# A change to a kernel

A Trainium2 kernel in raw Bass. Each change is traced through the code before it is run; then its result is given, and at the end why.

## The inputs

From the reference program:

~~~python
kernel_name = 'mk_vit_tower_cls_d2_tok_img1024_r4_108501'
~~~

The reference program's inputs, by name, type and shape:

~~~text
x: float32 [8, 1, 512, 256]
cls_tok: float32 [1, 1, 256]
L0_tok_w_qkv: float32 [768, 256]
L0_tok_b_qkv: float32 [768]
L0_tok_w_out: float32 [256, 256]
L0_tok_b_out: float32 [256]
L0_attn_W_alpha_w: float32 [256, 256]
L0_attn_W_alpha_b: float32 [256]
L0_attn_W_B_w: float32 [256, 256]
L0_attn_W_B_b: float32 [256]
L0_attn_W_C_w: float32 [256, 256]
L0_attn_W_C_b: float32 [256]
L0_attn_D_param: float32 [256]
L0_attn_ln_w: float32 [256]
L0_attn_ln_b: float32 [256]
L0_ffn_w1: float32 [1024, 256]
L0_ffn_conv_w: float32 [1024, 1, 3]
L0_ffn_conv_b: float32 [1024]
L0_ffn_w2: float32 [256, 1024]
L1_attn_W_in: float32 [1024, 256]
L1_attn_conv_w: float32 [512, 1, 4]
L1_attn_conv_b: float32 [512]
L1_attn_A_log: float32 [512, 16]
L1_attn_W_dt: float32 [512, 64]
L1_attn_b_dt: float32 [512]
L1_attn_W_B: float32 [16, 256]
L1_attn_W_C: float32 [16, 256]
L1_attn_W_out: float32 [256, 512]
L1_ffn_w_gate: float32 [1024, 256]
L1_ffn_w_up: float32 [1024, 256]
L1_ffn_w_down: float32 [256, 1024]
~~~

## The kernel

This version passes the check below. Parts that the changes do not touch are left out, as marked.

~~~python
from collections import namedtuple
from contextlib import ExitStack
import numpy as np
import concourse.bass as bass
from concourse import mybir
F32 = mybir.dt.float32
BF16 = mybir.dt.bfloat16
ALU = mybir.AluOpType
ACT = mybir.ActivationFunctionType
AX_X = mybir.AxisListType.X
B, S, D = 8, 512, 256
T = S + 1
P = 128
# ... lines 14 to 20 left out
DI, NS, DTR = 512, 16, 64
DT = DI // P
PAIR = 2
# ... lines 24 to 59 left out
GU_ORDER = ["G0", "G1"] + [n for c in range(HT - 2) for n in (f"G{c + 2}", f"U{c}")] + [f"U{HT - 2}", f"U{HT - 1}"]
# ... lines 61 to 69 left out
def plan_fills():
# ... lines 71 to 104 left out
    order.append(("first", 0))
# ... lines 106 to 162 left out
Ahead = namedtuple("Ahead", "full high rest mid low stacked")
def build(nc, x, w, scratch, out):
    with ExitStack() as ctx:
# ... lines 166 to 168 left out
        def signal(name):
            signals.append(ctx.enter_context(nc.semaphore(name)))
            return signals[-1]
# ... lines 172 to 186 left out
        first = sb("first", [P, PAIR, 32])
        b0 = sb("b0", [P, PAIR, NS, DT])
        wy0 = sb("wy0", [P, PAIR * KT])
        dx0 = sb("dx0", [P, PAIR, DT]); y0 = sb("y0", [P, DT, PAIR])
# ... lines 191 to 205 left out
        mid = sb("mid", [P, PAIR * 4 * DT * T])
# ... lines 207 to 210 left out
        mb = mid[:, 0:H * S].bitcast(BF16)
# ... lines 212 to 218 left out
        vaug = mid[:, H * S:H * S + PAIR * QT * H * 32].rearrange("p (b k h e) -> p b k h e", b=PAIR, k=QT, h=H)
        spare_v = [mid[:, H * S + n * S:H * S + n * S + S] for n in range(4)]
# ... lines 221 to 245 left out
        def mid2(p, n):
            o = p * 4 * DT * T + n * KT * T
            return mid[:, o:o + KT * T].rearrange("p (c t) -> p c t", c=KT)
        def mid1(p, n):
            o = p * 4 * DT * T + n * T
            return mid[:, o:o + T]
        def mid4(p, n):
            o = p * 4 * DT * T + n * DT * T
            return mid[:, o:o + DT * T].rearrange("p (c t) -> p c t", c=DT)
        def mid_bf(p, n, c):
            o = p * 4 * DT * T + n * KT * T
            return mid[:, o:o + c * T // 2 + c % 2].bitcast(BF16)[:, 0:c * T].rearrange("p (c t) -> p c t", c=c)
# ... lines 258 to 326 left out
        setup_pool = ctx.enter_context(nc.semaphore("setup_pool"))
        setup_dve = ctx.enter_context(nc.semaphore("setup_dve"))
        setup_act = ctx.enter_context(nc.semaphore("setup_act"))
        stored = ctx.enter_context(nc.semaphore("stored"))
        x_in = [ctx.enter_context(nc.semaphore(f"x_in{p}")) for p in range(PAIR)]
        at_first = Ahead(*[ctx.enter_context(nc.semaphore(f"at_first_{n}")) for n in Ahead._fields])
        n_ln, n_q = 5 * PAIR, 4 * PAIR
        full = [signal(f"slot{k}_full") for k in range(4)]
        qk_high = signal("qk_high")
        qk_rest = signal("qk_rest")
        ahead = Ahead(*[signal(f"ahead_{n}") for n in Ahead._fields])
        qk_mid = signal("qk_mid")
        qk_low = signal("qk_low")
        v_ready = signal("v_ready")
        pads = signal("pads")
        parts_stored = signal("parts_stored")
        stacked0 = [signal(f"stacked0{j}") for j in range(NG)]
        stacked1 = [signal(f"stacked1{j}") for j in range(NG)]
        unit_full = signal("unit_full")
        unit_free = signal("unit_free")
        nm_done = signal("nm_done")
        nm_stacked = signal("nm_stacked")
        st_full = signal("st_full")
        probs_ready = signal("probs_ready")
        pv_done = signal("pv_done")
        o_copied = signal("o_copied")
        l_shuffled = signal("l_shuffled")
        l_inverse = signal("l_inverse")
        o_steps = signal("o_steps")
        o_normed = signal("o_normed")
        l_steps = signal("l_steps")
        cls_ready = signal("cls_ready")
        ln_centered = signal("ln_centered")
        ln_squared = signal("ln_squared")
        ln_rstd = signal("ln_rstd")
        ln_normed = signal("ln_normed")
        affine = signal("affine")
        alpha_ready = signal("alpha_ready")
        u_ready = signal("u_ready")
        l0_scanned = signal("l0_scanned")
        h1_part = signal("h1_part")
        h1_ready = signal("h1_ready")
        absmax_part = signal("absmax_part")
        token_max = signal("token_max")
        rows_copied = signal("rows_copied")
        q_scale = signal("q_scale")
        q_scaled = signal("q_scaled")
        pool_scaled = signal("pool_scaled")
        q_first = signal("q_first")
        q_lifted = signal("q_lifted")
        q_ready = signal("q_ready")
        f_copied = signal("f_copied")
        f_pool = signal("f_pool")
        f_dve = signal("f_dve")
        f_mid = signal("f_mid")
        f_tap1 = signal("f_tap1")
        f_tap2 = signal("f_tap2")
        f_silu = signal("f_silu")
        res_scaled = signal("res_scaled")
        h_ready = signal("h_ready")
        m_tap0 = signal("m_tap0")
        m_tap = signal("m_tap")
        m_silu = signal("m_silu")
        z_silu = signal("z_silu")
        bc_split = signal("bc_split")
        sp_pre = signal("sp_pre")
        sp_act = signal("sp_act")
        sp_round = signal("sp_round")
        sp_sum = signal("sp_sum")
        dt_ready = signal("dt_ready")
        dtx_ready = signal("dtx_ready")
        b_spread = signal("b_spread")
        c_spread = signal("c_spread")
        bc_first = signal("bc_first")
        first_copied = signal("first_copied")
        first_state = signal("first_state")
        b_turned = signal("b_turned")
        dtx_full = signal("dtx_full")
        dtx_turned = signal("dtx_turned")
        diagonals = signal("diagonals")
        bx_full = signal("bx_full")
        decay = signal("decay")
        c_copied = signal("c_copied")
        b_used = signal("b_used")
        b_copied = signal("b_copied")
        b_pool = signal("b_pool")
        tail_pool = signal("tail_pool")
        tail_dve = signal("tail_dve")
        y_tail = signal("y_tail")
        scanned = signal("scanned")
        hc_ready = signal("hc_ready")
        y_summed = signal("y_summed")
        gated = signal("gated")
        w_full = signal("w_full")
        w_copied = signal("w_copied")
        w_first_full = signal("w_first_full")
        w_first = signal("w_first")
        h3_ready = signal("h3_ready")
        g_copied = signal("g_copied")
        g_pool = signal("g_pool")
        g_dve = signal("g_dve")
        g_silu = signal("g_silu")
        prod = signal("prod")
        prod_abs = signal("prod_abs")
        prod_max = signal("prod_max")
        half_max = signal("half_max")
        taps_ready = signal("taps_ready")
        raw_n = KT * HID
        raws = [big[:, o:o + raw_n] for o in (0, raw_n, 2 * W8, 2 * W8 + raw_n, 2 * W8 + 2 * raw_n)]
        CLAMPED = [8 + 5 + 2 + n for n in (3, 5, 7, 9, 10)]
        raw_w = [(w1, "w1"), (w2, "w2"), (wg, "wg"), (wu, "wu"), (wd, "wd")]
        qk_weights = [(wq, "wq"), (wk, "wk")]
        n_qk = len(qk_weights) + 1
        plain = [(wv, "wv"), (wo, "wo"), (wa, "wa"), (wB, "wB"), (wC, "wC"), (wx, "wx"),
                 (wz, "wz"), (wbc, "wbc"), (wout, "wout")]
        n_plain = len(plain) + 2
        wtot = psum[:, 2 * (1 - NEXT[0] % 2) * BANK:2 * (1 - NEXT[0] % 2) * BANK + 8]
        def heads_of(part, j):
            o = j % 2 * (P // 2)
            return scratch[part, j // 2, o:o + P // 2].rearrange("(d h) q -> d h q", d=HD)
        def col(name, k=0):
            return vec[:, VEC[name] + k:VEC[name] + k + 1]
        def q_of(q, p):
            return q * PAIR + p + 1
        def ln_of(q, p):
            return q_of(max(q - 1, 0), p)
        numbers = [sig.num for sig in signals]
        signal_range = range(min(numbers), max(numbers) + 1)
        def q_step(q, p, n):
            return PAIR * sum(Q_STEPS[:q]) + p * Q_STEPS[q] + n
        def q_inverse(q, p):
            return q_step(q, p, 4 if q == 3 else 2)
        readers = {}
        for p in range(PAIR):
            for q in (0, 2, 3, 4):
                readers[f"mean{q}", p] = (ln_centered, ln_of(q, p))
                readers[f"var{q}", p] = (ln_rstd, 2 * PAIR * max(q, 1) + (2 * p if q == 4 else p) + 1)
            for q in range(4):
                readers[f"T{q}", p] = (token_max, 2 * q_of(q, p))
                readers[f"I{q}", p] = (rows_copied, 2 * q_of(q, p) - 1)
                readers[f"S{q}", p] = (rows_copied, 2 * q_of(q, p))
# ... lines 468 to 475 left out
            for c in range(HT):
# ... lines 477 to 479 left out
                readers[f"G{c}", p] = (g_copied if c in POOL_G else g_dve, tile_count(POOL_G, p, c))
# ... lines 481 to 490 left out
        readers["first", 0] = (b_turned, 1)
# ... lines 492 to 502 left out
        def _(sp):
# ... lines 504 to 524 left out
            def stack_first(sems):
                for part, made in enumerate((sems.high, sems.mid, sems.low)):
# ... lines 527 to 532 left out
            def turn(i, last):
# ... lines 534 to 548 left out
                def stack_rest(j):
                    if j == NG // 2:
                        sp.wait_ge(at_first.mid, 4)
# ... lines 552 to 587 left out
        def _(pe):
# ... lines 589 to 600 left out
            def turn_products(i, last):
# ... lines 602 to 660 left out
                def token_rows(q, pairs=range(PAIR)):
                    for p in pairs:
                        if f"I{q}_{p}" in WARM:
                            warm(f"I{q}", p, WARM[f"I{q}_{p}"])
                        for name, which, step in (("I", 2, q_inverse(q, p)), ("S", 3, q_step(q, p, Q_STEPS[q]))):
# ... lines 666 to 668 left out
                            for c, (t0, n) in enumerate(CHUNKS):
                                mm = nc.tensor.matmul(o[:, t0:t0 + n], tok[0:n, p, which, c:c + 1].broadcast_to([n, P]),
# ... lines 671 to 809 left out
                        if s == CONV_LAG + PE_CONV[0]:
                            pe.wait_ge(taps_ready, 3 * len(PE_CONV) + 2 * PAIR)
                        pe.wait_ge(f_pool, tile_count(POOL_F, p, c))
                        convolve(p, c)
                for p in range(PAIR):
                    token_maxima(1, (p,))
                    token_rows(1, (p,))
                down_project(0, "g", w2)
                layer_norm(3, lambda p: hres[:, p])
                warm("d0", 0, WARM["LN3"])
                def step_products(p):
                    pe.wait_ge(ln_normed, q_of(3, p))
                    for c in range(DT):
                        fill(f"d{c}", p, [(wdt[:, c * P:(c + 1) * P], big_un(p)[:, 0])])
                def inputs(name, p):
                    wt, c = (wx if name[0] == "x" else wz), int(name[1])
                    fill(name, p, [(wt[:, k, c * P:(c + 1) * P], big_un(p)[:, k]) for k in range(KT)])
                step_products(0)
                for p in range(PAIR):
                    if p:
                        pe.wait_ge(ln_normed, q_of(3, p))
                    fill("bc", p, [(wbc[:, k], big_un(p)[:, k]) for k in range(KT)], rows=96)
                step_products(1)
                for c in range(DT):
                    inputs(f"x{c}", 0)
                slot_free("first", 0)
                pe.wait_ge(bc_first, 1)
                nc.tensor.matmul(flat_slot("first", 0)[:, 0:PAIR * 32], ones96[:, :],
                                 bc0[:, :, :].rearrange("p b r -> p (b r)"), start=True, stop=True)
                pe.wait_ge(bc_split, 6 * PAIR)
                for p in range(PAIR):
                    for q in range(QT):
                        o = PAIR * 32 + (QT * p + q) * NS
                        mm = nc.tensor.matmul(flat_slot("first", 0)[:, o:o + NS], bcp[:, p, 1 + q * P:1 + (q + 1) * P],
                                              sel[:, 0:NS], start=True, stop=True)
                mm.then_inc(full[FILLS["first", 0][0]], 1)
                for name, p in IN_ORDER:
                    inputs(name, p)
                pe.wait_ge(bc_split, 6 * PAIR)
                def spread_row(k, r, o):
                    return nc.tensor.matmul(o, sel[:, r:r + 1].broadcast_to([96, P]), bcp[:, k // NS, 1:T],
                                            start=True, stop=True)
                def spread_b(k):
                    if k:
                        pe.wait_ge(b_copied, k)
                    else:
                        pe.wait_ge(z_silu, LAST_Z)
                    spread_row(k, k % NS, b_psum).then_inc(b_spread, 1)
                def spread_c(k):
                    if k:
                        pe.wait_ge(c_copied, k)
                    else:
                        pe.wait_ge(w_first, 1)
                    if k and by_pe(k - 1):
                        pe.wait_ge(scanned, DT * k)
                    if k % NS == 2:
                        pe.wait_ge(dtx_turned, k // NS + 1)
                    spread_row(k, NS + k % NS, c_psum).then_inc(c_spread, 1)
                def add_y(k, c):
                    n = k % NS
                    if c == 0:
                        pe.wait_ge(hc_ready, k + 1)
                    if n == 0 and k:
                        pe.wait_ge(gated, c + 1)
                    mm = nc.tensor.matmul(y_psum[:, c], ident[:, :], st(1, k)[:, c], start=(n == 0), stop=(n == NS - 1))
                    if c == DT - 1:
                        mm.then_inc(y_summed, 1)
                def turn_dtx(p, k):
                    pe.wait_ge(c_copied, k + 1)
                    pe.wait_ge(dtx_ready, p + 1)
                    for q in range(QT):
                        mm = nc.tensor.transpose(c_parts[:, q], mid4(p, 3)[:, DT - 1, 1 + q * P:1 + (q + 1) * P],
                                                 ident[:, :])
                    mm.then_inc(dtx_full, 1)
                def multiply_b(k):
                    pe.wait_ge(c_copied, k + 1)
                    pe.wait_ge(diagonals, QT * (PE_STEPS.index(k) + 1))
                    for q in range(QT):
                        mm = nc.tensor.matmul(c_parts[:, q], dtx_t(k // NS)[:, q], diagonal(k)[:, q], start=True, stop=True)
                    mm.then_inc(bx_full, 1)
                def project_first():
                    pe.wait_ge(z_silu, DT * PAIR)
                    pe.wait_ge(first_state, PAIR + 6)
                    for c in range(KT):
                        for k in range(DT):
                            mm = nc.tensor.matmul(c_psum[:, PAIR * c:PAIR * c + PAIR], wout[:, k, c * P:(c + 1) * P],
                                                  y0[:, k, :], start=(k == 0), stop=(k == DT - 1))
                    mm.then_inc(w_first_full, 1)
                def project(o, p, c):
                    for k in range(DT):
                        mm = nc.tensor.matmul(o, wout[:, k, c * P:(c + 1) * P], mid4(p, 0)[:, k, 1:T],
                                              start=(k == 0), stop=(k == DT - 1))
                    return mm
                spread_b(0)
                project_first()
                spread_b(1)
                spread_c(0)
                for k in range(PAIR * NS):
                    if k + 2 < PAIR * NS:
                        spread_b(k + 2)
                    if k % NS == 1:
                        turn_dtx(k // NS, k)
                    if k >= PAIR * NS - 2:
                        c = k - (PAIR * NS - 2)
                        if c:
                            pe.wait_ge(w_copied, 1)
                        else:
                            pe.wait_ge(b_copied, NS * PAIR)
                            pe.wait_ge(gated, DT)
                        project(b_psum, 0, c).then_inc(w_full, 1)
                    if k:
                        add_y(k - 1, 0)
                    if k + 1 < PAIR * NS:
                        spread_c(k + 1)
                    if k:
                        add_y(k - 1, 1)
                        add_y(k - 1, 2)
                    if by_pe(k + 1):
                        multiply_b(k + 1)
                    if k:
                        add_y(k - 1, 3)
                for n, c in enumerate(TAIL_ORDER):
                    if c < TAIL_DVE:
                        pe.wait_ge(tail_pool, c + 1)
                    else:
                        pe.wait_ge(tail_dve, c - TAIL_DVE + 1)
                    nc.tensor.matmul(y_psum[:, c], ident[:, :], st(1, PAIR * NS - 1)[:, c], start=False,
                                     stop=True).then_inc(y_tail, 1)
                def mean4(p):
                    pe.wait_ge(h3_ready, 3 * p + 3)
                    fill("mean4", p, [(mean_w[:, :], hres[:, p, k]) for k in range(KT)])
                def variance4(p):
                    pe.wait_ge(ln_squared, ln_of(4, p))
                    fill("var4", p, [(mean_w[:, :], mid2(p, 2)[:, k]) for k in range(KT)])
                def project_last(c):
                    slot_free(f"w{c}", 1)
                    project(flat_slot(f"w{c}", 1), 1, c).then_inc(full[FILLS[f"w{c}", 1][0]], 1)
                pe.wait_ge(scanned, DT * NS * PAIR)
                mean4(0)
# ... lines 949 to 958 left out
                for p in range(PAIR):
                    for n, name in enumerate(GU_ORDER):
# ... lines 961 to 967 left out
                        wt, c = (wg if name[0] == "G" else wu), int(name[1])
# ... lines 969 to 999 left out
        def _(act):
# ... lines 1001 to 1012 left out
            def mid_ahead(sems, k):
                act.wait_ge(sems.rest, k + 1)
                run(parts[0][:, 1, QK_PLACE[k]], rest0[k], ACT.Copy).then_inc(sems.mid, 1)
            def turn_functions(i, last):
# ... lines 1017 to 1130 left out
                def step_inputs(p):
                    for c in range(DT):
                        wait_full(act, f"d{c}", p)
                        run(mid4(p, 2)[:, c], slot(f"d{c}", p), ACT.Identity, bias=col("bdt", c)).then_inc(sp_pre, 1)
                def absolute(p):
                    act.wait_ge(sp_pre, DT * (p + 1))
                    run(mid4(p, 3), mid4(p, 2), ACT.Abs).then_inc(sp_act, 1)
                def exponential(p):
                    act.wait_ge(sp_act, 3 * p + 1)
                    run(mid4(p, 3), mid4(p, 3), ACT.Exp, scale=-1.0).then_inc(sp_act, 1)
                def logarithm(p):
                    act.wait_ge(sp_act, 3 * p + 2)
                    run(big4(p, 0), mid4(p, 3), ACT.Ln, bias=1.0).then_inc(sp_act, 1)
                def first_tap(p, c):
                    wait_full(act, f"x{c}", p)
                    run(mid4(p, 0)[:, c], slot(f"x{c}", p), ACT.Identity, bias=col("mb", c),
                                  scale=col("mw", 4 * c + 3)).then_inc(m_tap0, 1)
                def silu(p, c):
                    act.wait_ge(m_tap, 3 * (DT * p + c) + 3)
                    run(mid4(p, 0)[:, c], mid4(p, 0)[:, c], ACT.Silu).then_inc(m_silu, 1)
                def silu_z(p, c):
                    wait_full(act, f"z{c}", p)
                    run(mid4(p, 1)[:, c], slot(f"z{c}", p), ACT.Silu).then_inc(z_silu, 1)
# ... lines 1154 to 1164 left out
                wait_full(act, "first", 0)
                run(first[:, :, :].rearrange("p b r -> p (b r)"), flat_slot("first", 0)[:, 0:PAIR * 32],
                    ACT.Copy).then_inc(first_copied, 1)
                run(b_t.rearrange("p b q n -> p (b q n)"),
                    flat_slot("first", 0)[:, PAIR * 32:PAIR * 32 + PAIR * QT * NS], ACT.Copy).then_inc(b_turned, 1)
# ... lines 1170 to 1191 left out
                act.wait_ge(dt_ready, PAIR)
# ... lines 1193 to 1206 left out
                for p in range(PAIR):
                    for n in range(NS):
                        k = NS * p + n
                        for c in range(DT):
# ... lines 1211 to 1220 left out
                            run(decays(j), mid4(p, 2)[:, c, 1:T], ACT.Exp,
# ... lines 1222 to 1252 left out
                for s in range(PAIR * HT + 5):
# ... lines 1254 to 1258 left out
                    if s < PAIR * HT and c in POOL_G:
                        wait_full(act, f"G{c}", p)
                        run(big8(p, 0)[:, c], slot(f"G{c}", p), ACT.Copy).then_inc(g_copied, 1)
# ... lines 1262 to 1305 left out
        def _(dve):
# ... lines 1307 to 1309 left out
            def over_channels(row, tiles=KT):
                return row.unsqueeze(1).broadcast_to([P, tiles, T])
# ... lines 1312 to 1340 left out
            def low_ahead(sems, k):
                dve.wait_ge(sems.mid, k + 1)
# ... lines 1343 to 1366 left out
            def turn_vectors(i, last):
# ... lines 1368 to 1456 left out
                def add_v(p, c):
                    wait_full(dve, f"v{c}", p)
                    V.tensor_tensor(vaug[:, p, 2 * c:2 * c + 2, :, 0:HD],
                                    flat_slot(f"v{c}", p).rearrange("p (t h e) -> p t h e", t=2, h=H),
                                    bv[:, :].rearrange("p (h e) -> p h e", h=H).unsqueeze(1).broadcast_to(
# ... lines 1462 to 1583 left out
                    if s == HT + 5:
                        dve.wait_ge(f_silu, HT)
                        half_max_of(0, 1)
                    if s == 2 * HT + 2:
                        dve.wait_ge(f_silu, HT + 4)
                        half_max_of(1, 0)
                scales(1, 0)
                dve.wait_ge(f_silu, HT * PAIR)
                half_max_of(1, 1)
                scale_tiles(1, 0)
                scales(1, 1)
                round_tiles(1, 0)
                scale_tiles(1, 1)
                round_tiles(1, 1)
                add_ffn(0, "g")
                layer_norm(3, lambda p: hres[:, p])
                def split_bc(p):
                    ps, dst = slot("bc", p, 96), bcp[:, p, 0:T]
                    r1, r2 = big_sq(p)[0:96, 0], big_sq(p)[0:96, 1]
                    wait_full(dve, "bc", p)
                    V.tensor_copy(dst, ps).then_inc(bc_split, 1)
                    dve.wait_ge(bc_split, 6 * p + 1)
                    V.tensor_tensor(r1, ps, dst, ALU.subtract).then_inc(bc_split, 1)
                    dve.wait_ge(bc_split, 6 * p + 2)
                    V.tensor_copy(dst[32:64], r1[32:64]).then_inc(bc_split, 1)
                    V.tensor_copy(dst[64:96], r1[64:96]).then_inc(bc_split, 1)
                    dve.wait_ge(bc_split, 6 * p + 4)
                    V.tensor_tensor(r2[64:96], r1[64:96], dst[64:96], ALU.subtract).then_inc(bc_split, 1)
                    dve.wait_ge(bc_split, 6 * p + 5)
                    V.tensor_copy(dst[64:96], r2[64:96]).then_inc(bc_split, 1)
                def round_up(p):
                    dve.wait_ge(sp_act, 3 * p + 2)
                    affine2(big4(p, 1), mid4(p, 3), 1.0, 1.0, ALU.add, ALU.subtract).then_inc(sp_round, 1)
                def taps(p, c):
                    k = DT * p + c
                    dve.wait_ge(m_tap0, k + 1)
                    xp, acc = slot(f"x{c}", p), mid4(p, 0)[:, c]
                    for n in range(1, 4):
                        if n > 1:
                            dve.wait_ge(m_tap, 3 * k + n - 1)
                        V.scalar_tensor_tensor(out=acc[:, n:T], in0=xp[:, 0:T - n], scalar=col("mw", 4 * c + 3 - n),
                                               in1=acc[:, n:T], op0=ALU.mult, op1=ALU.add).then_inc(m_tap, 1)
                def step_sizes(p):
                    flat = mid4(p, 2).rearrange("p c t -> p (c t)")
                    dve.wait_ge(sp_sum, 2 * p + 2)
                    V.scalar_tensor_tensor(out=flat, in0=flat, scalar=0.0,
                                                       in1=big4(p, 1).rearrange("p c t -> p (c t)"),
                                                       op0=ALU.max, op1=ALU.add).then_inc(dt_ready, 1)
                split_bc(0)
                split_bc(1)
                dve.wait_ge(bc_split, 6 * PAIR)
                V.tensor_tensor(bc0[:, :, :], sel[:, :].unsqueeze(1).broadcast_to([96, PAIR, 32]),
                                bcp[:, :, 0:1].broadcast_to([96, PAIR, 32]), ALU.mult).then_inc(bc_first, 1)
                round_up(0)
                for c in range(DT):
                    taps(0, c)
                step_sizes(0)
                round_up(1)
                for c in range(DT):
                    taps(1, c)
                dve.wait_ge(first_copied, 1)
                for p in range(PAIR):
                    V.tensor_tensor(bxc0[:, p], first[:, p, 0:NS], first[:, p, NS:2 * NS], ALU.mult).then_inc(
                        first_state, 1)
                dve.wait_ge(first_state, PAIR)
                V.tensor_reduce(s0[:, :], bxc0[:, :, :], AX_X, ALU.add).then_inc(first_state, 1)
                step_sizes(1)
# ... lines 1651 to 1666 stand in the diff
                        dve.wait_ge(hc_ready, k - 2)
                    m = b_dve(k)
                    dve.wait_ge(dtx_ready, k // NS + 1)
                    V.tensor_tensor(st(0, k)[:, 0:m], mid4(k // NS, 3)[:, 0:m, 1:T],
                                    b_psum.unsqueeze(1).broadcast_to([P, m, S]), ALU.mult).then_inc(b_used, 1)
                def gate(c):
                    dve.wait_ge(y_summed, NS)
                    V.tensor_tensor(mid4(0, 0)[:, c, 1:T], y_psum[:, c], mid4(0, 1)[:, c, 1:T],
                                    ALU.mult).then_inc(gated, 1)
                def add_first(p):
                    V.tensor_tensor(hres[:, p, :, 0], hres[:, p, :, 0],
                                    wy0[:, :].rearrange("p (c b) -> p b c", b=PAIR)[:, p], ALU.add).then_inc(
                        h3_ready, 1)
                def add_output(p, c, a):
                    V.tensor_tensor(hres[:, p, c, 1:T], hres[:, p, c, 1:T], a, ALU.add).then_inc(h3_ready, 1)
                def finish_scan():
                    k = PAIR * NS - 1
                    dve.wait_ge(c_copied, k + 1)
                    dve.wait_ge(y_summed, k - 1)
                    for c in range(TAIL_DVE, DT):
                        dve.wait_ge(scanned, DT * k + c + 1)
                        V.tensor_tensor(st(1, k)[:, c], st(0, k)[:, c], c_psum, ALU.mult).then_inc(tail_dve, 1)
                    dve.wait_ge(w_first, 1)
                    add_first(0)
                    dve.wait_ge(w_copied, 1)
                    add_output(0, 0, mid1(0, 10)[:, 1:T])
                    dve.wait_ge(w_full, 2)
                    add_output(0, 1, b_psum)
                    for n, c in enumerate(TAIL_ORDER):
                        dve.wait_ge(y_tail, n + 1)
# ... lines 1697 to 1702 stand in the diff
                                           in1=mid4(p, 1)[:, :, 0], op0=ALU.mult, op1=ALU.mult).then_inc(first_state, 1)
                dve.wait_ge(first_state, PAIR + 6)
                for k in range(PAIR * NS):
                    p, n = divmod(k, NS)
                    if k and k + 1 < PAIR * NS:
                        spread(k + 1)
                    dve.wait_ge(b_used, k + 1)
                    for c in range(DT):
                        dve.wait_ge(decay, DT * k + c + 1)
                        if c == b_dve(k):
                            dve.wait_ge(b_pool, k + 1)
                        bx = st(0, k)[:, c]
                        if c >= b_end(k):
                            dve.wait_ge(bx_full, PE_STEPS.index(k) + 1)
                            bx = c_psum
                        V.tensor_tensor_scan(st(0, k)[:, c], decays(DT * k + c), bx, b0[:, p, n, c:c + 1],
                                             ALU.mult, ALU.add).then_inc(scanned, 1)
                        if k == 0 and c == 1:
                            spread(1)
                        if k == NS + 1:
                            gate(c)
                finish_scan()
                def centre4(p):
                    wait_full(dve, "mean4", p)
                    V.tensor_tensor(mid2(p, 0), hres[:, p], over_channels(slot("mean4", p)), ALU.subtract).then_inc(
                        ln_centered, 1)
                def normalise4(p):
                    dve.wait_ge(ln_rstd, 8 * PAIR + 2 * p + 2)
                    V.tensor_tensor(mid2(p, 0), mid2(p, 0), over_channels(mid1(p, 14)), ALU.mult).then_inc(ln_normed, 1)
                    dve.wait_ge(ln_normed, q_of(4, p))
                    absmax(2, p, mid2(p, 0))
                centre4(0)
                add_first(1)
                wait_full(dve, "w0", 1)
                add_output(1, 0, flat_slot("w0", 1))
                normalise4(0)
                wait_full(dve, "w1", 1)
                add_output(1, 1, flat_slot("w1", 1))
                scales(2, 0)
                centre4(1)
                quantise(2, 0, mid2(0, 0), mid2(0, 2), mid_bf(0, 1, 2))
                normalise4(1)
                for s in range(PAIR * HT + 6):
                    if s == AT_T2:
                        scales(2, 1)
                    if s == AT_I2 + 1:
                        quantise(2, 1, mid2(1, 0), mid2(1, 2), mid_bf(1, 1, 2))
                    if s == AT_T3:
                        scales(3, 0)
                    p, c = divmod(s, HT)
                    if s < PAIR * HT and c not in POOL_G:
                        dve.wait_ge(rows_copied, 2 * q_of(2, p))
                        wait_full(dve, f"G{c}", p)
                        V.tensor_tensor(big8(p, 0)[:, c], slot(f"G{c}", p), mid1(p, 9), ALU.mult).then_inc(g_dve, 1)
                    p, c = divmod(s - 3, HT)
                    if 0 <= p < PAIR:
                        wait_full(dve, f"U{c}", p)
                        dve.wait_ge(g_silu, HT * p + c + 1)
                        V.tensor_tensor(big8(p, 1)[:, c], slot(f"U{c}", p), big8(p, 0)[:, c], ALU.mult).then_inc(
                            prod, 1)
                    p, c = divmod(s - 6, HT)
                    if 0 <= p < PAIR and c:
                        running_max(p, c)
                scale_tiles(3, 0)
                scales(3, 1)
                round_tiles(3, 0)
                if not last:
# ... lines 1770 to 1776 left out
                add_ffn(1, "y", (0,))
                if not last:
                    for k in range(2, 4):
                        low_ahead(ahead, k)
                add_ffn(1, "y", (1,))
                dve.wait_ge(h_ready, 4 * PAIR)
                dve.drain().then_inc(dve_done, 1)
            with dve.Fori(0, TURNS - 1) as i:
                turn_vectors(i, False)
            turn_vectors(TURNS - 1, True)
        @block.gpsimd
        def _(pool):
            G = nc.gpsimd
            G.memset(ident[:, :], 0.0).then_inc(setup_pool, 1)
            G.memset(sel[:, :], 0.0).then_inc(setup_pool, 1)
            pool.wait_ge(setup_pool, 2)
            G.affine_select(out=ident[:, :], in_=ident[:, :], compare_op=ALU.not_equal, fill=1.0, base=0,
                            pattern=[[-1, P]], channel_multiplier=1).then_inc(setup_pool, 1)
            for c in range(3):
                pool.wait_ge(setup_pool, 3 + c)
                G.affine_select(out=sel[:, :], in_=sel[:, :], compare_op=ALU.not_equal, fill=1.0, base=-32 * c,
                                pattern=[[-1, 32]], channel_multiplier=1).then_inc(setup_pool, 1)
            pool.wait_ge(setup_dve, SETUP_DVE)
            with pool.Fori(0, TURNS) as i:
                pool.wait_ge(turn_start, i + 1)
                pool.nop(nofuse=True)
                G.memset(stacks[ROWS_MAX:KROWS, :, 1].rearrange("p j h q -> p j (h q)"), 1.0).then_inc(pads, 1)
                pool.wait_ge(pads, 1)
                G.memset(vaug[:, :, :, :, HD:32].rearrange("p b k h e -> p (b k h) e"), 1.0).then_inc(pads, 1)
                for k, c in enumerate(QK_PLACE):
                    pool.wait_ge(qk_mid, k + 1)
                    G.tensor_tensor(parts[1][:, 2, c], qkf[:, c], parts[1][:, 1, c], ALU.subtract).then_inc(qk_low, 1)
                for g in range(DVE_NORM):
                    pool.wait_ge(l_inverse, 2 * g + 2)
                    r = normed(g)
                    G.tensor_tensor(lsum[:, :], lsum[:, :], r, ALU.mult).then_inc(o_steps, 1)
                    pool.wait_ge(o_steps, 3 * g + 1)
                    G.tensor_scalar(lsum[:, :], lsum[:, :], -1.0, 2.0, ALU.mult, ALU.add).then_inc(o_steps, 1)
                    G.tensor_tensor(r, osb[:, :], r, ALU.mult).then_inc(o_steps, 1)
                    pool.wait_ge(o_steps, 3 * g + 3)
                    G.tensor_tensor(r, r, lsum[:, :], ALU.mult).then_inc(o_normed, 1)
                for p in range(PAIR):
                    if p == 0:
                        pool.wait_ge(pv_done, NGRP)
                    G.memset(mid2(p, 3)[:, :, 0:1], 0.0).then_inc(pads, 1)
                pool.wait_ge(unit_full, UNITS["O", PAIR - 1, 1] + 1)
                for c in PE_CONV:
                    for k in range(3):
                        G.tensor_scalar(tap(c, k), ident[:, :], col("cw", 3 * c + k), 0.0, ALU.mult, ALU.add).then_inc(
                            taps_ready, 1)
                for p in range(PAIR):
                    for columns in pad_columns(p):
                        G.memset(columns, 0.0).then_inc(taps_ready, 1)
                for p in range(PAIR):
                    pool.wait_ge(rows_copied, 2 * q_of(0, p))
                    for c in POOL_F:
                        pool.wait_ge(f_copied, tile_count(POOL_F, p, c))
                        G.tensor_tensor(big8(p, 0)[:, c], big8(p, 0)[:, c], mid1(p, 9), ALU.mult).then_inc(f_pool, 1)
                for p in range(PAIR):
                    pool.wait_ge(rows_copied, 2 * q_of(1, p) - 1)
                    G.tensor_tensor(
                        big8(p, 0)[:, DVE_TILES:], big8(p, 1)[:, DVE_TILES:],
                        mid1(p, 8).unsqueeze(1).broadcast_to([P, HT - DVE_TILES, T]), ALU.mult).then_inc(pool_scaled, 1)
                for p in range(PAIR):
                    e, u1 = mid4(p, 3), big4(p, 1)
                    pool.wait_ge(sp_round, p + 1)
                    G.tensor_tensor(u1, e, u1, ALU.subtract).then_inc(sp_sum, 1)
# ... lines 1844 to 1850 stand in the diff
                def spread_pool(k):
                    m = b_dve(k)
                    if k >= 3:
                        pool.wait_ge(hc_ready, k - 2)
                    pool.wait_ge(b_copied, k + 1)
                    G.tensor_tensor(st(0, k)[:, m:b_end(k)], mid4(k // NS, 3)[:, m:b_end(k), 1:T],
                                    b_row(k).unsqueeze(1).broadcast_to([P, b_end(k) - m, S]), ALU.mult).then_inc(b_pool, 1)
                pool.wait_ge(dtx_ready, PAIR)
                spread_pool(0)
                spread_pool(1)
                for k in range(PAIR * NS - 1):
                    pool.wait_ge(scanned, DT * (k + 1))
                    pool.wait_ge(c_copied, k + 1)
                    if k >= 2:
                        pool.wait_ge(y_summed, k - 1)
                    G.tensor_tensor(st(1, k), st(0, k), c_row(k).unsqueeze(1).broadcast_to([P, DT, S]), ALU.mult).then_inc(
                        hc_ready, 1)
                    if k + 2 < PAIR * NS:
                        spread_pool(k + 2)
                k = PAIR * NS - 1
                pool.wait_ge(c_copied, k + 1)
                pool.wait_ge(y_summed, k - 1)
                for c in range(TAIL_DVE):
                    pool.wait_ge(scanned, DT * k + c + 1)
                    G.tensor_tensor(st(1, k)[:, c], st(0, k)[:, c], c_row(k), ALU.mult).then_inc(tail_pool, 1)
                for p in range(PAIR):
                    pool.wait_ge(rows_copied, 2 * q_of(2, p))
                    for c in POOL_G:
                        pool.wait_ge(g_copied, tile_count(POOL_G, p, c))
                        G.tensor_tensor(big8(p, 0)[:, c], big8(p, 0)[:, c], mid1(p, 9), ALU.mult).then_inc(g_pool, 1)
                for p in range(PAIR):
                    pool.wait_ge(rows_copied, 2 * q_of(3, p) - 1)
                    G.tensor_tensor(
                        big8(p, 0)[:, DVE_TILES:], big8(p, 1)[:, DVE_TILES:],
                        mid1(p, 8).unsqueeze(1).broadcast_to([P, HT - DVE_TILES, T]), ALU.mult).then_inc(pool_scaled, 1)
                pool.wait_ge(pool_scaled, 2 * PAIR)
                pool.drain().then_inc(pool_done, 1)
_WEIGHTS = ["w1", "w2", "wg", "wu", "wd", "wq", "wk", "wv", "wo", "wa", "wB", "wC", "wx", "wz", "wbc", "wout", "wdt",
            "vec", "bv"]
def kernel(**inputs):
    import numpy as _np
    import concourse.bacc as _bacc
    from concourse import mybir as _mybir
    from concourse.bass_utils import run_bass_kernel_spmd as _run
    a = {k: _np.asarray(v) for k, v in inputs.items()}
    qkv = a["L0_tok_w_qkv"].reshape(H, 3, HD, D)
    bqkv = a["L0_tok_b_qkv"].reshape(H, 3, HD)
    def by_feature(m):
        return m.reshape(NG, HG, HD, -1).transpose(0, 2, 1, 3).reshape(D, -1)
    w_out = a["L0_tok_w_out"].T.reshape(NG, HG, HD, D)
    wo = _np.zeros((NG, HG, 32, D), _np.float32)
    wo[:, :, :HD] = w_out
    wB, wC = a["L1_attn_W_B"], a["L1_attn_W_C"]
    cols = {
        "bq": by_feature(bqkv[:, 0]).reshape(KT, P).T, "bk": by_feature(bqkv[:, 1]).reshape(KT, P).T,
        "bo": a["L0_tok_b_out"].reshape(KT, P).T,
        "lnw": a["L0_attn_ln_w"].reshape(KT, P).T, "lnb": a["L0_attn_ln_b"].reshape(KT, P).T,
        "ba": a["L0_attn_W_alpha_b"].reshape(KT, P).T, "bB": a["L0_attn_W_B_b"].reshape(KT, P).T,
        "bC": a["L0_attn_W_C_b"].reshape(KT, P).T, "Dp": a["L0_attn_D_param"].reshape(KT, P).T,
        "cls": a["cls_tok"].reshape(KT, P).T,
        "cw": a["L0_ffn_conv_w"].reshape(HT, P, 3).transpose(1, 0, 2).reshape(P, -1),
        "cb": a["L0_ffn_conv_b"].reshape(HT, P).T,
        "mw": a["L1_attn_conv_w"].reshape(DT, P, 4).transpose(1, 0, 2).reshape(P, -1),
        "mb": a["L1_attn_conv_b"].reshape(DT, P).T, "bdt": a["L1_attn_b_dt"].reshape(DT, P).T,
        "alog": a["L1_attn_A_log"].reshape(DT, P, NS).transpose(1, 0, 2).reshape(P, -1),
    }
    ws = {
        "w1": a["L0_ffn_w1"].T, "w2": a["L0_ffn_w2"].T, "wg": a["L1_ffn_w_gate"].T, "wu": a["L1_ffn_w_up"].T,
        "wd": a["L1_ffn_w_down"].T,
        "wq": by_feature(qkv[:, 0]).T, "wk": by_feature(qkv[:, 1]).T, "wv": qkv[:, 2].reshape(D, D).T,
        "wo": wo.reshape(NG * P, D),
        "wa": a["L0_attn_W_alpha_w"].T, "wB": a["L0_attn_W_B_w"].T, "wC": a["L0_attn_W_C_w"].T,
        "wx": a["L1_attn_W_in"][:DI].T, "wz": a["L1_attn_W_in"][DI:].T,
        "wbc": _np.concatenate([wB, wC] * 3).T, "wout": a["L1_attn_W_out"].T, "wdt": _np.concatenate([a["L1_attn_W_dt"].T, _np.zeros((P - DTR, DI), _np.float32)]),
        "vec": _np.concatenate([cols[n] for n in VEC], axis=1),
        "bv": _np.broadcast_to(bqkv[:, 2].reshape(1, D), (P, D)),
    }
    nc = _bacc.Bacc("TRN2", target_bir_lowering=False, num_devices=1)
# ... lines 1929 to 1940 left out
~~~

## The check

Each version is built for the chip and then run in the instruction-level simulator with its race detector on. The run must end, and the outputs must be finite and agree with the reference within bounds. A version can fail by a data race, a semaphore race, a deadlock, NaN or inf, wrong values, a read of memory that it has not written, or a refusal by the build. The simulator fills memory that was never written with NaN and refuses most reads of bytes that still belong to an earlier tile.

## Change 1, to the kernel above

~~~diff
--- before.py
+++ after.py
@@ -1651,16 +1651,6 @@
                 dve.wait_ge(dt_ready, 1)
                 dve.wait_ge(m_silu, DT)
                 V.tensor_tensor(mid4(0, 3), mid4(0, 2), mid4(0, 0), ALU.mult).then_inc(dtx_ready, 1)
-                dve.wait_ge(dt_ready, PAIR)
-                dve.wait_ge(m_silu, DT * PAIR)
-                both = mid[:, :].rearrange("p (b n c t) -> p b n c t", b=PAIR, n=4, c=DT)
-                V.tensor_tensor(dx0[:, :, :], both[:, :, 2, :, 0], both[:, :, 0, :, 0], ALU.mult).then_inc(
-                    first_state, 1)
-                dve.wait_ge(first_state, PAIR + 2)
-                for p in range(PAIR):
-                    V.tensor_tensor(b0[:, p], dx0[:, p].unsqueeze(1).broadcast_to([P, NS, DT]),
-                                    first[:, p, 0:NS].unsqueeze(2).broadcast_to([P, NS, DT]), ALU.mult).then_inc(
-                                        first_state, 1)
                 def spread(k):
                     dve.wait_ge(b_spread, k + 1)
                     if k >= 3:
@@ -1697,6 +1687,16 @@
                         V.tensor_tensor(mid4(PAIR - 1, 0)[:, c, 1:T], y_psum[:, c], mid4(PAIR - 1, 1)[:, c, 1:T],
                                         ALU.mult).then_inc(gated, 1)
                 spread(0)
+                dve.wait_ge(dt_ready, PAIR)
+                dve.wait_ge(m_silu, DT * PAIR)
+                both = mid[:, :].rearrange("p (b n c t) -> p b n c t", b=PAIR, n=4, c=DT)
+                V.tensor_tensor(dx0[:, :, :], both[:, :, 2, :, 0], both[:, :, 0, :, 0], ALU.mult).then_inc(
+                    first_state, 1)
+                dve.wait_ge(first_state, PAIR + 2)
+                for p in range(PAIR):
+                    V.tensor_tensor(b0[:, p], dx0[:, p].unsqueeze(1).broadcast_to([P, NS, DT]),
+                                    first[:, p, 0:NS].unsqueeze(2).broadcast_to([P, NS, DT]), ALU.mult).then_inc(
+                                        first_state, 1)
                 dve.wait_ge(z_silu, DT * PAIR)
                 for p in range(PAIR):
                     V.scalar_tensor_tensor(out=y0[:, :, p], in0=dx0[:, p], scalar=s0[:, p:p + 1],
@@ -1844,7 +1844,6 @@
                     pool.wait_ge(sp_act, 3 * p + 3)
                     pool.wait_ge(sp_sum, 2 * p + 1)
                     G.tensor_tensor(u1, big4(p, 0), u1, ALU.add).then_inc(sp_sum, 1)
-                pool.wait_ge(first_state, PAIR + 4)
                 pool.wait_ge(dt_ready, PAIR)
                 pool.wait_ge(m_silu, DT * PAIR)
                 G.tensor_tensor(mid4(1, 3), mid4(1, 2), mid4(1, 0), ALU.mult).then_inc(dtx_ready, 1)
~~~

### Trace

1. The diff in order.
 - Hunk 1 (DVE): removes from just after the `mid4(0, 3)` product the waits on `dt_ready` PAIR and `m_silu` DT*PAIR, the `dx0` product and the two `b0` products (`first_state` increments).
 - Hunk 2 (DVE): puts the same lines after `spread(0)`, before the `y0` products.
 - Hunk 3 (Pool): removes `pool.wait_ge(first_state, PAIR + 4)` before the Pool product into `mid4(1, 3)`, which increments `dtx_ready`.

2. Counts of `first_state` with PAIR = 2. The `bxc0` loop gives 2, the `tensor_reduce` into `s0` gives 3, `dx0` gives 4, `b0` gives 5 and 6, and `y0` gives 7 and 8. All come from DVE. `wait_ge(first_state, PAIR + 2)` is 4, which still covers `dx0`. The wait for PAIR + 6 = 8, in DVE before the scan and in `project_first`, still covers all. The move leaves these numbers unchanged.

3. Does `spread(0)` need anything that now comes later? It waits `b_spread` 1 and `dtx_ready` 1, and reads `mid4(0, 3)` and `b_psum`. PE's `spread_b(0)` waits `z_silu` LAST_Z; `project_first` with its `first_state` 8 comes after it on PE. So `spread(0)` does not wait on `b0` through the printed lines. Some ACT lines are left out, but nothing printed closes a cycle.

4. Does the late `dx0` read changed bytes? It reads column t = 0 of `mid4(p, 2)` and `mid4(p, 0)`. `gate` writes only `1:T` of `mid4(0, 0)`, later on DVE itself. Pool's product writes `mid4(1, 3)`, plane n = 3, while `dx0` reads planes 0 and 2. No overlap. `b0` reads `first` and `dx0`, neither of which Pool's product touches. The scans that read `b0` come after the wait for 8.

5. Are the operands of Pool's product still ready without the removed wait? `dt_ready` 2 covers `mid4(1, 2)`, since both `step_sizes` are on DVE, and `m_silu` 8 covers all silus into `mid4(1, 0)`. For the old contents of `mid4(1, 3)`, Pool has waited `sp_act` 6 (the logarithm's read), `sp_round` 2 (the `round_up` read), and its own `sp_sum` increments. Its `sp_sum` read of `e` precedes `dt_ready` 2 through `step_sizes(1)`, which waits `sp_sum` 4. The data operands are covered.

6. What else did the removed wait order? `dtx_ready` has two increments on two engines. DVE: `V.tensor_tensor(mid4(0, 3), mid4(0, 2), mid4(0, 0), ALU.mult).then_inc(dtx_ready, 1)`. Pool: `G.tensor_tensor(mid4(1, 3), ...).then_inc(dtx_ready, 1)`. The readers of value 1 are `spread(k)` for k below 16 (`k // NS + 1` = 1) and PE's `turn_dtx(0, ...)`, with `pe.wait_ge(dtx_ready, p + 1)`. They take the first count to mean `mid4(0, 3)`.

7. Before the change, Pool waited for `first_state` 6. The second `b0` product stood behind the `mid4(0, 3)` product in DVE's queue, which the Trainium skill's PSUM page calls strict FIFO. So DVE supplied count 1 and Pool count 2.

8. After the change, can Pool's increment arrive first? Pool needs `dt_ready` 2, made by `step_sizes(1)`, and `m_silu` 8. DVE issues the `mid4(0, 3)` product after `step_sizes(1)`, with waits `dt_ready` 1 and `m_silu` 4, both already met by then. Both products therefore become ready near the same moment, on two engines. No semaphore makes Pool's product follow DVE's: `dt_ready` 2 comes from an instruction ahead of DVE's product, and `m_silu` comes from ACT. Pool's product is probably slower (the skill's GPSIMD page gives about twice for two inputs), but duration is not an order.

9. Consequence: `dtx_ready` 1 may be Pool's. DVE's `spread(0)` can then read `mid4(0, 3)` before DVE's own write has landed; the skill's VectorE page says queue order there does not make a read after write safe. PE's `turn_dtx(0)` reads the same plane, DT - 1, under the same ambiguous count. Pool's own wait for PAIR needs both and is safe. For the second pair, value 2 also needs both.

10. The forecast: counts, cycles and moved operands hold, while `dtx_ready` 1 can be met by either of two unordered increments. The possible stale reads of `mid4(0, 3)` follow from that, so the semaphore race is expected as the first report; finite values would probably survive on the likely timing.

Verdict before the run: it fails with a semaphore race (chance of passing: 5 in 100).

### Result

The version failed with a semaphore race.

~~~text
SemaphoreRace: DVE (I-8071) waits for semaphore $202 dtx_ready >= 1, which can be met by DVE (I-8068) (incremented it to 1) and also by Pool (I-10324) (incremented it to 2): on hardware the wait may pass after either.
~~~

## Trying a fix

Steps 6 to 8 found this: in dtx_ready ($202), DVE I-8068 is the product into mid4(0, 3), Pool I-10324 that into mid4(1, 3), and I-8071 the reader's wait in spread(0). Pool must wait for count 1; that orders both readers without restoring the b0 wait.

~~~diff
--- before.py
+++ after.py
@@ -1847,4 +1847,5 @@
                 pool.wait_ge(dt_ready, PAIR)
                 pool.wait_ge(m_silu, DT * PAIR)
+                pool.wait_ge(dtx_ready, 1)
                 G.tensor_tensor(mid4(1, 3), mid4(1, 2), mid4(1, 0), ALU.mult).then_inc(dtx_ready, 1)
                 def spread_pool(k):
~~~

Pool's increment now follows the DVE increment that each wait for 1 counts, in spread(k) and turn_dtx(0, 1) alike. No cycle appears: the DVE product precedes spread(0) and needs only dt_ready 1 and m_silu 4. The totals stay the same. The remaining risk is an order in left-out lines or an alias of st(0, 0) that first_state 6 used to protect; nothing printed shows one, so a pass is likely. Chance of passing: 90 in 100.

The patched version passed the check.

The pass confirms that no race is reported once Pool waits for `dtx_ready` 1, and that no deadlock follows; it was not run on a chip. The patch cures the fault but gives up the overlap of the two products. "needs only dt_ready 1 and m_silu 4" is false: that product also stands behind `step_sizes(1)`, which waits for `sp_sum` 4, raised earlier by Pool.

## Why change 1 failed

An increment that a wait did not count is safe when it is ordered after the wait, or after the increments that the wait counted; Pool's had neither order. Before the change, the wait for `first_state` 6 gave the second: the last `b0` product stood behind DVE's product in a queue that the Trainium skill's PSUM page calls strict FIFO.

On a chip, if Pool's increment came first, `spread(0)` could read `mid4(0, 3)` unfinished; the skill's VectorE page measured stale same-engine reads without a semaphore. That order was not run.

The trace in hindsight. The forecast was right. Step 6 decided it, by finding two producers of `dtx_ready` and readers of value 1; steps 7 and 8 showed that the deleted `first_state` wait was the printed order between them. Step 8's "both already met by then" rests on left-out ACT lines for `m_silu` 4, and its "near the same moment" is a guess; the finding needs neither. The patched version's pass bears out the missing order. Steps 9 and 10 go too far where they count a read by `turn_dtx(0)` among the possible stale ones. PE has by then waited in `project_first` for `first_state` 8, and the `y0` products that raise it stand behind the `mid4(0, 3)` product in DVE's queue. Only `spread(0)` is exposed, since the later `spread(k)` also come after a wait for `first_state` 8.

To carry over. When a change deletes a wait in front of an increment, list every engine that raises that semaphore, and check whether the deleted wait was what fixed which increment comes first for a reader of a low count.
